# A change to a kernel

A Trainium2 kernel in Tile. Each change is traced through the code before it is run; then its result is given, and at the end why.

## The inputs

From the reference program:

~~~python
kernel_name = 'mk_seq_preln_d2_jaxref_r8_551a5b'
~~~

The reference program's inputs, by name, type and shape:

~~~text
L0_attn_x: float32 [4, 512, 128]
L0_attn_norm_m_w: float32 [128]
L0_attn_in_proj_w: float32 [512, 128]
L0_attn_conv_w: float32 [256, 1, 4]
L0_attn_conv_b: float32 [256]
L0_attn_x_proj_w: float32 [33, 256]
L0_attn_dt_w: float32 [256, 1]
L0_attn_dt_b: float32 [256]
L0_attn_A_log: float32 [256, 16]
L0_attn_D_skip: float32 [256]
L0_attn_out_proj_w: float32 [128, 256]
L0_attn_norm_attn_w: float32 [128]
L0_attn_q_w: float32 [128, 128]
L0_attn_k_w: float32 [64, 128]
L0_attn_v_w: float32 [64, 128]
L0_attn_o_w: float32 [128, 128]
L0_attn_norm_ffn_w: float32 [128]
L0_attn_gate_w: float32 [341, 128]
L0_attn_up_w: float32 [341, 128]
L0_attn_down_w: float32 [128, 341]
L0_ffn_W_fc: float32 [512, 128]
L0_ffn_ln_w: float32 [512]
L0_ffn_ln_b: float32 [512]
L0_ffn_W_proj: float32 [128, 512]
L1_attn_W_in: float32 [128, 512]
L1_attn_conv_w: float32 [4, 1, 256]
L1_attn_conv_b: float32 [256]
L1_attn_W_x: float32 [256, 96]
L1_attn_W_dt: float32 [64, 256]
L1_attn_b_dt: float32 [256]
L1_attn_A_log: float32 [256, 16]
L1_attn_D: float32 [256]
L1_attn_W_out: float32 [256, 128]
L1_ffn_router_w: float32 [128, 8]
L1_ffn_router_b: float32 [8]
L1_ffn_w1: float32 [8, 128, 1024]
L1_ffn_w2: float32 [8, 512, 128]
~~~

## The kernel

This version passes the check below.

~~~python
from contextlib import ExitStack
import concourse.bass as bass
import concourse.tile as tile
from concourse import mybir
from concourse._compat import with_exitstack
from concourse.masks import make_causal_mask, make_identity
F32 = mybir.dt.float32
I32 = mybir.dt.int32
BF16 = mybir.dt.bfloat16
U32 = mybir.dt.uint32
AF = mybir.ActivationFunctionType
ALU = mybir.AluOpType
AX = mybir.AxisListType
PSUM = bass.MemoryType.PSUM
DRAM = bass.MemoryType.DRAM
P = 128
B, T, D = 4, 512, 128
NT = T // P
INNER, NB = 256, 2
NS, KC = 16, 4
DTR1 = 64
HEADS, HD = 4, 32
FFN = 341
FCH = [(0, 128), (128, 128), (256, 85)]
HID, NHC = 512, 4
E, EF = 8, 512
NX = NT + E - 1
WX = 2 * EF + (EF // P) * D
NG = 2
SCALE = HD ** -0.5
NEG = -1e30
_WIDTHS = [
    ("norm_m", 1), ("norm_a", 1), ("norm_f", 1),
    ("cb0", NB), ("db0", NB), ("al0", NB * NS), ("ds0", NB),
    ("lnw", NHC), ("lnb", NHC),
    ("cb1", NB), ("db1", NB), ("al1", NB * NS), ("ds1", NB),
]
COLS, _at = {}, 0
for _n, _w in _WIDTHS:
    COLS[_n] = (_at, _w)
    _at += _w
NV = _at
class Net:
    def __init__(self, ctx, tc, a, out):
        self.tc, self.nc, self.a, self.out = tc, tc.nc, a, out
        pool = lambda name, bufs, **k: ctx.enter_context(tc.tile_pool(name=name, bufs=bufs, **k))
        self.const = pool("const", 1)
        self.tok = pool("tok", 2)
        self.feat = pool("feat", 2)
        self.scan = pool("scan", 2)
        self.small = pool("small", 2)
        self.p_mm = pool("p_mm", 3, space=PSUM)
        self.p_b = pool("p_b", 2, space=PSUM)
        self.p_y = pool("p_y", 1, space=PSUM)
        self.dram = pool("dram", 2, space=DRAM)
        self.x = [None] * B
    def c(self, name, shape, dtype=F32):
        return self.const.tile(shape, dtype, tag=name, name=name)
    def t4(self, name, bufs=None):
        return self.tok.tile([P, NT, D], F32, tag=name, name=name, bufs=bufs)
    def ft(self, name, shape, bufs=None, tag=None):
        return self.feat.tile(shape, F32, tag=tag or name, name=name, bufs=bufs)
    def big(self, name, shape):
        return self.ft(name, shape, tag="big")
    def mm(self, name):
        return self.p_mm.tile([P, T], F32, tag="mm", name=name)
    def mm4(self, name):
        return self.p_mm.tile([P, NT, D], F32, tag="mm", name=name)
    def sm(self, name, shape, bufs=None):
        return self.small.tile(shape, F32, tag=name, name=name, bufs=bufs)
    def vec(self, name):
        at, w = COLS[name]
        return self.vecs[:, at:at + w]
    def load(self, name, shape, view=None):
        t = self.c(f"w_{name}", shape)
        self.nc.sync.dma_start(out=t, in_=self.a[name] if view is None else view)
        return t
    def rows(self, name, chunks):
        w = self.a[name].shape[1]
        return self.load(name, [P, chunks, w], self.a[name].rearrange("(c p) n -> p c n", p=P))
    def setup(self):
        nc = self.nc
        self.load_x(0)
        self.vecs = self.load("vecs", [P, NV])
        self.taps, self.wz, self.step, self.wbc, self.neg_a = [], [], [], [], []
        self.projections(0, "in_proj_t", 1)
        self.ident = self.c("ident", [P, P])
        make_identity(nc, self.ident)
        self.causal = self.c("causal", [P, P])
        make_causal_mask(nc, self.causal, mask_val=NEG)
        self.nhalf = self.c("nhalf", [P, NT])
        nc.gpsimd.memset(self.nhalf, -0.5)
        self.ones = self.c("ones", [P, P])
        nc.gpsimd.memset(self.ones, 1.0)
        self.index = self.c("index", [P, NT, E])
        nc.gpsimd.iota(
            self.index, pattern=[[0, NT], [1, E]], base=-E, channel_multiplier=0,
            allow_small_or_imprecise_dtypes=True,
        )
        for layer in range(2):
            ex = self.c(f"expa{layer}", [P, NB * NS])
            nc.scalar.activation(ex, self.vec(f"al{layer}"), AF.Exp)
            na = self.c(f"nega{layer}", [P, NB * NS])
            nc.vector.tensor_scalar(na, ex, -1.0, None, ALU.mult)
            self.neg_a.append(na)
        pick = self.c("pick", [96, NS])
        nc.vector.tensor_tensor(pick, self.ident[:96, 0:NS], self.ident[:96, 32:32 + NS], ALU.add)
        nc.vector.tensor_tensor(pick, pick, self.ident[:96, 64:64 + NS], ALU.add)
        self.sel = self.c("sel", [96, NS, P], BF16)
        nc.vector.tensor_copy(self.sel, pick.unsqueeze(2).to_broadcast([96, NS, P]))
        self.xpad = []
        for k in range(2):
            t = self.c(f"xpad{k}", [P, KC - 1 + T])
            nc.gpsimd.memset(t[:, 0:KC - 1], 0.0)
            self.xpad.append(t)
        self.decay = []
        for k in range(3):
            t = self.c(f"decay{k}", [P, NG, T])
            nc.gpsimd.memset(t[:, :, 0:1], 0.0)
            self.decay.append(t)
        self.wout0 = self.rows("out_proj_t", NB)
        for b in range(1, B):
            self.load_x(b)
        self.wq = self.load("q_t", [D, D])
        self.wk = self.c("w_k_rep", [D, HEADS, HD])
        kt = self.a["k_t"]
        for h in range(HEADS):
            g = h // 2
            nc.sync.dma_start(out=self.wk[:, h, :], in_=kt[:, g * HD:(g + 1) * HD])
        self.wv = self.load("v_t", [D, 2 * HD])
        self.wo = self.load("o_t", [D, D])
        self.wg = self.load("gate_t", [D, FFN])
        self.wu = self.load("up_t", [D, FFN])
        self.wd = self.c("w_down", [P, len(FCH), D])
        for i, (f0, fn) in enumerate(FCH):
            nc.sync.dma_start(out=self.wd[:fn, i, :], in_=self.a["down_t"][f0:f0 + fn, :])
        raw = self.big("raw_fc", [D, HID])
        nc.sync.dma_start(out=raw, in_=self.a["fc_t"])
        self.wfc = self.ternary("fc", raw, [D, HID])
        raw = self.big("raw_pr", [P, NHC, D])
        nc.sync.dma_start(out=raw, in_=self.a["proj_t"].rearrange("(c p) n -> p c n", p=P))
        self.wpr = self.ternary("pr", raw, [P, NHC, D])
        self.projections(1, "win1", DTR1)
        self.wout1 = self.rows("wout1", NB)
        self.wr = self.load("router_w", [D, E])
        self.br = self.load("router_b", [P, E], self.a["router_b"].partition_broadcast(P))
        self.before = self.c("before", [P, P], BF16)
        nc.gpsimd.memset(self.before, 1.0)
        nc.gpsimd.affine_select(
            out=self.before, in_=self.before, pattern=[[1, P]], compare_op=ALU.is_gt,
            fill=0.0, base=0, channel_multiplier=-1,
        )
        self.ones_b = self.c("ones_b", [P, P], BF16)
        nc.gpsimd.memset(self.ones_b, 1.0)
        self.steps_k = self.c("steps_k", [P, E, NT])
        nc.gpsimd.iota(
            self.steps_k, pattern=[[0, E], [P, NT]], base=0, channel_multiplier=0,
            allow_small_or_imprecise_dtypes=True,
        )
        self.slot = self.c("slot", [P, NX, E])
        nc.gpsimd.iota(
            self.slot, pattern=[[1, NX], [0, E]], base=0, channel_multiplier=0,
            allow_small_or_imprecise_dtypes=True,
        )
        zero = self.big("zero", [P, NX, D])
        nc.gpsimd.memset(zero, 0.0)
        self.sorted = []
        for k in range(2):
            d = self.dram.tile([NX * P, D], F32, tag=f"sorted{k}", name=f"sorted{k}", bufs=1)
            nc.sync.dma_start(out=d.rearrange("(j p) d -> p j d", p=P), in_=zero)
            self.sorted.append(d)
    def projections(self, layer, win, dtr):
        nc = self.nc
        self.wz.append(self.load(f"z{layer}", [D, INNER], self.a[win][:, INNER:]))
        wx = self.ft("raw_in", [D, INNER], tag="pr", bufs=4)
        nc.sync.dma_start(out=wx, in_=self.a[win][:, :INNER])
        row = self.big("raw_cw", [P, KC, INNER])
        nc.sync.dma_start(
            out=row.rearrange("p k n -> p (k n)"), in_=self.a["cw_rows"][layer].partition_broadcast(P)
        )
        w = self.c(f"taps{layer}", [P, KC, INNER])
        nc.vector.tensor_tensor(w, row, wx.unsqueeze(1).to_broadcast([P, KC, INNER]), ALU.mult)
        self.taps.append(w)
        bc = self.ft("raw_bc", [P, NB, 2 * NS], tag="qT", bufs=1)
        nc.sync.dma_start(out=bc, in_=self.a[f"bc{layer}"].rearrange("(c p) n -> p c n", p=P))
        w = self.c(f"wbc{layer}", [P, NB, P])
        nc.gpsimd.memset(w, 0.0)
        for k in range(3):
            nc.gpsimd.tensor_copy(w[:, :, 32 * k:32 * k + NS], bc[:, :, 0:NS])
        nc.gpsimd.tensor_copy(w[:, :, 96:96 + NS], bc[:, :, NS:2 * NS])
        self.wbc.append(w)
        down = self.ft("raw_down", [DTR1, INNER], tag="pr", bufs=4)
        up = self.ft("raw_up", [DTR1, INNER], tag="pr", bufs=4)
        nc.sync.dma_start(out=down[:dtr], in_=self.a[f"down{layer}"])
        nc.sync.dma_start(out=up[:dtr], in_=self.a[f"up{layer}"])
        ps = self.mm("step_ps").rearrange("p (c n) -> p c n", c=NB)
        for c in range(NB):
            nc.tensor.matmul(
                ps[:, c, :], lhsT=down[:dtr, c * P:(c + 1) * P], rhs=up[:dtr], start=True, stop=True
            )
        w = self.c(f"step{layer}", [P, NB, INNER])
        nc.scalar.copy(w, ps)
        self.step.append(w)
    def ternary(self, name, raw, shape):
        nc = self.nc
        col = self.c(f"abs_{name}", [P, 1])
        nc.vector.tensor_reduce(
            col, raw, AX.X if len(shape) == 2 else AX.XY, ALU.add, apply_absolute_value=True
        )
        ps = self.mm(f"abs_ps_{name}")
        nc.tensor.matmul(ps[:, 0:1], lhsT=self.ones, rhs=col, start=True, stop=True)
        thr = self.c(f"thr_{name}", [P, 1])
        nc.vector.tensor_scalar(thr, ps[:, 0:1], 0.5 / (D * HID), 0.5e-6, ALU.mult, ALU.add)
        nthr = self.c(f"nthr_{name}", [P, 1])
        nc.vector.tensor_scalar(nthr, thr, -1.0, None, ALU.mult)
        low = self.big(f"low_{name}", shape)
        nc.vector.tensor_scalar(low, raw, nthr, None, ALU.is_lt)
        w = self.c(f"tern_{name}", shape)
        nc.vector.scalar_tensor_tensor(w, raw, thr, low, ALU.is_gt, ALU.subtract)
        return w
    def load_x(self, b):
        self.x[b] = self.tok.tile([P, NT, D], F32, tag="x", name=f"x_{b}", bufs=B)
        self.nc.sync.dma_start(out=self.x[b], in_=self.a["x"][b].rearrange("(t p) d -> p t d", p=P))
    def rstd(self, name, var, eps):
        nc = self.nc
        ve = self.sm("ve", [P, NT], bufs=4)
        nc.gpsimd.tensor_scalar(ve, var, eps, None, ALU.add)
        r = self.sm("r", [P, NT], bufs=4)
        nc.gpsimd.tensor_tensor(r, ve, self.nhalf, ALU.pow)
        return r
    def moments(self, name, parts):
        nc = self.nc
        mv = self.sm("mv", [P, NT, 2], bufs=4)
        for t, part in enumerate(parts):
            st = self.sm("st", [P, 6], bufs=4)
            nc.vector.bn_stats(st, part)
            nc.vector.bn_aggr(mv[:, t, :], st)
        return mv
    def layernorm(self, name, x):
        nc = self.nc
        mv = self.moments(name, [x[:, t, :] for t in range(NT)])
        r = self.rstd(name, mv[:, :, 1], 1e-5)
        y = self.t4("h", bufs=3) if name == "in" else self.t4("ln")
        for t in range(NT):
            nc.vector.tensor_scalar(
                y[:, t, :], x[:, t, :], mv[:, t, 0:1], r[:, t:t + 1], ALU.subtract, ALU.mult
            )
        return y
    def rmsnorm(self, name, x):
        nc = self.nc
        ss = self.sm("ss", [P, NT], bufs=4)
        y = self.t4("ln")
        for t in range(NT):
            nc.scalar.activation(y[:, t, :], x[:, t, :], AF.Square, scale=D ** -0.5, accum_out=ss[:, t:t + 1])
        r = self.rstd(name, ss, 1e-6)
        for t in range(NT):
            nc.vector.tensor_scalar(y[:, t, :], x[:, t, :], r[:, t:t + 1], None, ALU.mult)
        return y
    def transposed(self, x, scale=None, to=None):
        nc = self.nc
        ps = self.mm("tp")
        for t in range(NT):
            nc.tensor.transpose(ps[:, t * P:(t + 1) * P], x[:, t, :], self.ident)
        y = self.ft("xT", [P, T]) if to is None else to
        if scale is None:
            nc.scalar.copy(y, ps)
        else:
            nc.scalar.activation(y, ps, AF.Identity, scale=scale)
        return y
    def front(self, b, layer, x, scale=None):
        nc = self.nc
        cb, db = (self.vec(f"{n}{layer}") for n in ("cb", "db"))
        taps, wz, step = self.taps[layer], self.wz[layer], self.step[layer]
        self.fronts += 1
        xpad = self.xpad[self.fronts % 2]
        xT = self.transposed(x, scale, to=xpad[:, KC - 1:])
        yield
        xs = self.ft("xs", [P, NB, T])
        for c in range(NB):
            ps = self.mm("conv_ps")
            for k in range(KC):
                nc.tensor.matmul(
                    ps, lhsT=taps[:, k, c * P:(c + 1) * P], rhs=xpad[:, k:k + T],
                    start=(k == 0), stop=(k == KC - 1),
                )
            nc.scalar.activation(xs[:, c, :], ps, AF.Silu, bias=cb[:, c:c + 1])
            yield
        sz = self.ft("sz", [P, NB, T])
        for c in range(NB):
            ps = self.mm("z_ps")
            nc.tensor.matmul(
                ps, lhsT=wz[:, c * P:(c + 1) * P], rhs=xT, start=True, stop=True
            )
            nc.scalar.activation(sz[:, c, :], ps, AF.Silu)
        yield
        ps = self.mm("bc_ps")
        for c in range(NB):
            nc.tensor.matmul(
                ps, lhsT=self.wbc[layer][:, c, :], rhs=xs[:, c, :], start=(c == 0), stop=(c == NB - 1)
            )
        crow = self.ft("crow", [P, T], tag="f", bufs=5)
        nc.scalar.copy(crow[96:96 + NS, :], ps[96:96 + NS, :])
        cd = self.dram.tile([NS, T], F32, tag="cd", name="cd")
        nc.sync.dma_start(out=cd, in_=crow[96:96 + NS, :])
        parts = self.feat.tile([96, T], BF16, tag="parts", name="parts")
        rest = self.ft("rest", [96, T], tag="f", bufs=5)
        nc.scalar.copy(parts, ps[0:96, :])
        for lo, hi in ((32, 64), (64, 96)):
            nc.vector.tensor_tensor(rest[lo:hi, :], ps[lo:hi, :], parts[lo:hi, :], ALU.subtract)
            nc.vector.tensor_copy(parts[lo:hi, :], rest[lo:hi, :])
        nc.vector.tensor_tensor(parts[64:96, :], rest[64:96, :], parts[64:96, :], ALU.subtract)
        yield
        delta = self.ft("delta", [P, NB, T])
        du = self.ft("du", [P, NB, T])
        half = []
        for c in range(NB):
            v, e = self.ft("sp_v", [P, T], tag="f", bufs=5), self.ft("sp_e", [P, T], tag="f", bufs=5)
            ps = self.mm("dl_ps")
            for i in range(NB):
                nc.tensor.matmul(
                    ps, lhsT=step[:, i, c * P:(c + 1) * P], rhs=xs[:, i, :],
                    start=(i == 0), stop=(i == NB - 1),
                )
            nc.scalar.activation(v, ps, AF.Identity, bias=db[:, c:c + 1])
            nc.scalar.activation(e, ps, AF.Abs, bias=db[:, c:c + 1])
            half.append((v, e))
        yield
        for c, (v, e) in enumerate(half):
            nc.scalar.activation(e, e, AF.Exp, scale=-1.0)
        for c, (v, e) in enumerate(half):
            ln = self.ft("sp_l", [P, T], tag="f", bufs=5)
            nc.scalar.activation(ln, e, AF.Ln, bias=1.0)
            nc.vector.scalar_tensor_tensor(v, v, 0.0, e, ALU.max, ALU.add)
            nc.gpsimd.tensor_tensor(ln, ln, e, ALU.subtract)
            nc.vector.scalar_tensor_tensor(e, e, -0.5, e, ALU.mult, ALU.mult)
            nc.vector.scalar_tensor_tensor(ln, ln, 0.0, e, ALU.min, ALU.max)
            nc.gpsimd.tensor_tensor(delta[:, c, :], v, ln, ALU.add)
            nc.gpsimd.tensor_tensor(du[:, c, :], delta[:, c, :], xs[:, c, :], ALU.mult)
            yield
        self.m[b] = xs, sz, delta, du, parts, cd
    def scan_states(self, b, layer):
        nc = self.nc
        xs, sz, delta, du, parts, cd = self.m[b]
        ds, neg_a = self.vec(f"ds{layer}"), self.neg_a[layer]
        jobs = [(c, n) for c in range(NB) for n in range(0, NS, NG)]
        fed = {}
        def feed(k):
            c, n = jobs[k]
            b_n = self.p_b.tile([P, NG, T], F32, tag="b_n", name="b_n")
            for i in range(NG):
                nc.tensor.matmul(b_n[:, i, :], lhsT=self.sel[:, n + i, :], rhs=parts, start=True, stop=True)
            da = self.decay[k % 3]
            for i in range(NG):
                nc.scalar.activation(
                    da[:, i, 1:], delta[:, c, 1:], AF.Exp,
                    scale=neg_a[:, c * NS + n + i:c * NS + n + i + 1],
                )
            rep = self.scan.tile([P, NG, T], F32, tag="rep", name="rep", bufs=3)
            nc.sync.dma_start(
                out=rep.rearrange("p n t -> p (n t)"),
                in_=cd[n:n + NG, :].rearrange("n t -> (n t)").partition_broadcast(P),
            )
            fed[k] = b_n, da, rep
        def drain(k):
            c, n = jobs[k]
            if n == 0:
                y[c] = self.p_y.tile([P, T], F32, tag="y", name="y")
            hs = done[k]
            for i in range(NG):
                nc.tensor.matmul(
                    y[c], lhsT=self.ident, rhs=hs[:, i, :],
                    start=(n + i == 0), stop=(n + i == NS - 1),
                )
            if n + NG == NS:
                nc.vector.scalar_tensor_tensor(
                    xs[:, c, :], xs[:, c, :], ds[:, c:c + 1], y[c], ALU.mult, ALU.add
                )
        y, done = {}, {}
        feed(0)
        for k, (c, n) in enumerate(jobs):
            if k + 1 < len(jobs):
                feed(k + 1)
            b_n, da, rep = fed.pop(k)
            nc.vector.tensor_tensor(
                b_n, b_n, du[:, c, :].unsqueeze(1).to_broadcast([P, NG, T]), ALU.mult
            )
            hs = self.scan.tile([P, NG, T], F32, tag="hs", name="hs", bufs=4)
            nc.vector.tensor_tensor_scan(
                hs.rearrange("p n t -> p (n t)"), da.rearrange("p n t -> p (n t)"),
                b_n.rearrange("p n t -> p (n t)"), 0.0, ALU.mult, ALU.add,
            )
            nc.gpsimd.tensor_tensor(hs, hs, rep, ALU.mult)
            done[k] = hs
            if k >= 2:
                drain(k - 2)
            yield
        drain(len(jobs) - 2)
        drain(len(jobs) - 1)
    def back(self, b, layer):
        nc = self.nc
        xs, sz = self.m[b][:2]
        wout = self.wout0 if layer == 0 else self.wout1
        nc.gpsimd.tensor_tensor(xs, xs, sz, ALU.mult)
        po = self.mm4("out_ps")
        for t in range(NT):
            for c in range(NB):
                nc.tensor.matmul(
                    po[:, t, :], lhsT=xs[:, c, t * P:(t + 1) * P], rhs=wout[:, c, :],
                    start=(c == 0), stop=(c == NB - 1),
                )
        return po
    def front0(self, b):
        self.h[b] = self.layernorm("in", self.x[b])
        x = self.rmsnorm("m", self.h[b])
        yield
        yield from self.front(b, 0, x, self.vec("norm_m"))
    def scan0(self, b):
        yield from self.scan_states(b, 0)
    def back0(self, b):
        h = self.h[b]
        self.nc.vector.tensor_tensor(h, h, self.back(b, 0), ALU.add)
    def attention(self, b):
        nc = self.nc
        h = self.h[b]
        xT = self.transposed(self.rmsnorm("a", h), self.vec("norm_a"))
        qT = self.ft("qT", [P, T], bufs=1)
        ps = self.mm("q_ps")
        nc.tensor.matmul(ps, lhsT=self.wq, rhs=xT, start=True, stop=True)
        nc.scalar.mul(qT, ps, SCALE)
        kT = self.ft("kT", [P, T], bufs=1)
        ps = self.mm("k_ps")
        nc.tensor.matmul(ps, lhsT=self.wk.rearrange("p h d -> p (h d)"), rhs=xT, start=True, stop=True)
        nc.scalar.copy(kT, ps)
        v = self.ft("v", [P, NT, 2 * HD], bufs=1)
        ps = self.mm4("v_ps")
        for t in range(NT):
            nc.tensor.matmul(
                ps[:, t, :2 * HD], lhsT=xT[:, t * P:(t + 1) * P], rhs=self.wv, start=True, stop=True
            )
        nc.scalar.copy(v, ps[:, :, :2 * HD])
        yield
        oT = self.ft("oT", [P, T], bufs=1)
        for hd in range(HEADS):
            hp = slice(hd * HD, (hd + 1) * HD)
            probs = []
            for i in range(NT):
                nk = (i + 1) * P
                ps = self.mm("s_ps")
                nc.tensor.matmul(
                    ps[:, :nk], lhsT=qT[hp, i * P:nk], rhs=kT[hp, :nk], start=True, stop=True
                )
                nc.vector.tensor_tensor(ps[:, i * P:nk], ps[:, i * P:nk], self.causal, ALU.add)
                nm = self.sm("nm", [P, 1], bufs=4)
                nc.vector.tensor_reduce(nm, ps[:, :nk], AX.X, ALU.max, negate=True)
                pr = self.ft("pr", [P, T], bufs=4)
                s = self.sm("s", [P, 1], bufs=4)
                nc.scalar.activation(pr[:, :nk], ps[:, :nk], AF.Exp, bias=nm, accum_out=s)
                rs = self.sm("rs", [P, 1], bufs=4)
                nc.vector.reciprocal(rs, s)
                nc.vector.tensor_scalar(pr[:, :nk], pr[:, :nk], rs, None, ALU.mult)
                probs.append(pr)
                yield
            po = self.mm("o_ps")
            for j in range(NT):
                w = (NT - j) * P
                tp = self.mm("tp")
                for i in range(j, NT):
                    nc.tensor.transpose(
                        tp[:, (i - j) * P:(i - j + 1) * P], probs[i][:, j * P:(j + 1) * P], self.ident
                    )
                pT = self.ft("pT", [P, T])
                nc.scalar.copy(pT[:, :w], tp[:, :w])
                g = hd // 2
                nc.tensor.matmul(
                    po[hp, j * P:], lhsT=v[:, j, g * HD:(g + 1) * HD], rhs=pT[:, :w],
                    start=(j == 0), stop=(j == NT - 1),
                )
                yield
            nc.scalar.copy(oT[hp, :], po[hp, :])
        ps = self.mm4("oproj_ps")
        for t in range(NT):
            nc.tensor.matmul(
                ps[:, t, :], lhsT=oT[:, t * P:(t + 1) * P], rhs=self.wo, start=True, stop=True
            )
        nc.vector.tensor_tensor(h, h, ps, ALU.add)
        xT = self.transposed(self.rmsnorm("f", h), self.vec("norm_f"))
        hT = self.big("hT", [P, len(FCH), T])
        for i, (f0, fn) in enumerate(FCH):
            pg = self.mm("gate_ps")
            nc.tensor.matmul(pg[:fn, :], lhsT=self.wg[:, f0:f0 + fn], rhs=xT, start=True, stop=True)
            pu = self.mm("up_ps")
            nc.tensor.matmul(pu[:fn, :], lhsT=self.wu[:, f0:f0 + fn], rhs=xT, start=True, stop=True)
            sg = self.ft("sg", [P, T], tag="sa", bufs=3)
            nc.scalar.activation(sg[:fn, :], pg[:fn, :], AF.Silu)
            nc.vector.tensor_tensor(hT[:fn, i, :], sg[:fn, :], pu[:fn, :], ALU.mult)
        yield
        ps = self.mm4("down_ps")
        for t in range(NT):
            for i, (f0, fn) in enumerate(FCH):
                nc.tensor.matmul(
                    ps[:, t, :], lhsT=hT[:fn, i, t * P:(t + 1) * P], rhs=self.wd[:fn, i, :],
                    start=(i == 0), stop=(i == len(FCH) - 1),
                )
        nc.vector.tensor_tensor(h, h, ps, ALU.add)
        nc.gpsimd.tensor_tensor(self.x[b], self.x[b], h, ALU.add)
        yield
    def bitffn(self, b):
        nc = self.nc
        xT = self.transposed(self.layernorm("b", self.x[b]))
        g = self.big("gelu", [P, NT, HID])
        for t in range(NT):
            ps = self.mm("fc_ps")
            nc.tensor.matmul(ps, lhsT=xT[:, t * P:(t + 1) * P], rhs=self.wfc, start=True, stop=True)
            nc.scalar.activation(g[:, t, :], ps, AF.Gelu)
        yield
        mv = self.moments("h", [g[:, t, :] for t in range(NT)])
        r = self.rstd("h", mv[:, :, 1], 1e-5)
        for t in range(NT):
            nc.vector.tensor_scalar(
                g[:, t, :], g[:, t, :], mv[:, t, 0:1], r[:, t:t + 1], ALU.subtract, ALU.mult
            )
        gT = self.big("geluT", [P, NHC, T])
        lw, lb = self.vec("lnw"), self.vec("lnb")
        for c in range(NHC):
            tp = self.mm("tp")
            for t in range(NT):
                nc.tensor.transpose(tp[:, t * P:(t + 1) * P], g[:, t, c * P:(c + 1) * P], self.ident)
            nc.scalar.activation(
                gT[:, c, :], tp, AF.Identity, scale=lw[:, c:c + 1], bias=lb[:, c:c + 1]
            )
            yield
        ps = self.mm4("proj_ps")
        for t in range(NT):
            for c in range(NHC):
                nc.tensor.matmul(
                    ps[:, t, :], lhsT=gT[:, c, t * P:(t + 1) * P], rhs=self.wpr[:, c, :],
                    start=(c == 0), stop=(c == NHC - 1),
                )
        nc.vector.tensor_tensor(self.x[b], self.x[b], ps, ALU.add)
    def front1(self, b):
        x = self.layernorm("s", self.x[b])
        yield
        yield from self.front(b, 1, x)
    def scan1(self, b):
        yield from self.scan_states(b, 1)
    def back1(self, b):
        self.nc.vector.tensor_tensor(self.x[b], self.x[b], self.back(b, 1), ALU.add)
    def experts(self, b):
        nc = self.nc
        ln = self.layernorm("e", self.x[b])
        xT = self.transposed(ln)
        ps = self.mm4("router_ps")
        for t in range(NT):
            nc.tensor.matmul(
                ps[:, t, :E], lhsT=xT[:, t * P:(t + 1) * P], rhs=self.wr, start=True, stop=True
            )
        lg = self.sm("lg", [P, NT, E])
        nc.vector.tensor_tensor(lg, ps[:, :, :E], self.br.unsqueeze(1).to_broadcast([P, NT, E]), ALU.add)
        mx = self.sm("mx", [P, NT])
        nc.vector.tensor_reduce(mx, lg, AX.X, ALU.max)
        mxb = mx.unsqueeze(2).to_broadcast([P, NT, E])
        first = self.sm("first", [P, NT, E])
        nc.vector.tensor_tensor(first, lg, mxb, ALU.is_equal)
        nc.vector.tensor_tensor(first, first, self.index, ALU.mult)
        at = self.sm("at", [P, NT])
        nc.vector.tensor_reduce(at, first, AX.X, ALU.min)
        hot = self.sm("hot", [P, NT, E])
        nc.vector.tensor_tensor(hot, self.index, at.unsqueeze(2).to_broadcast([P, NT, E]), ALU.is_equal)
        nc.vector.tensor_tensor(lg, lg, mxb, ALU.subtract)
        nc.scalar.activation(lg, lg, AF.Exp)
        sum_e = self.sm("sum_e", [P, NT])
        nc.vector.tensor_reduce(sum_e, lg, AX.X, ALU.add)
        top = self.sm("top", [P, NT])
        nc.vector.reciprocal(top, sum_e)
        hb = self.small.tile([P, NT, E], BF16, tag="hot_b", name="hot_b")
        nc.vector.tensor_copy(hb, hot)
        rk = self.mm("rank_ps")[:, :NT * E].rearrange("p (t e) -> p t e", e=E)
        nc.tensor.matmul(rk, lhsT=self.before, rhs=hb, start=True, stop=False)
        for s in range(1, NT):
            nc.tensor.matmul(
                rk[:, s:, :], lhsT=self.ones_b, rhs=hb[:, :NT - s, :], start=False, stop=(s == NT - 1)
            )
        ct = self.mm("count_ps")[:, :E]
        for t in range(NT):
            nc.tensor.matmul(ct, lhsT=self.ones_b, rhs=hb[:, t, :], start=(t == 0), stop=(t == NT - 1))
        over = self.sm("over", [P, E, NT])
        nc.vector.tensor_tensor(over, ct.unsqueeze(2).to_broadcast([P, E, NT]), self.steps_k, ALU.is_gt)
        tiles = self.sm("tiles", [P, E])
        nc.vector.tensor_reduce(tiles, over, AX.X, ALU.add)
        end = self.sm("end", [P, E])
        nc.vector.tensor_tensor_scan(end, self.ones[:, :E], tiles, 0.0, ALU.mult, ALU.add)
        base = self.sm("base", [P, E])
        nc.vector.tensor_tensor(base, end, tiles, ALU.subtract)
        nc.vector.tensor_scalar(base, base, float(P), None, ALU.mult)
        at = self.sm("slot_of", [P, NT, E])
        nc.vector.tensor_tensor(at, base.unsqueeze(1).to_broadcast([P, NT, E]), rk, ALU.add)
        nc.vector.tensor_tensor(at, at, hot, ALU.mult)
        pos = self.sm("pos", [P, NT])
        nc.vector.tensor_reduce(pos, at, AX.X, ALU.add)
        posi = self.small.tile([P, NT], I32, tag="pos_i", name="pos_i")
        nc.vector.tensor_copy(posi, pos)
        past = self.sm("past", [P, NX, E])
        nc.vector.tensor_tensor(past, end.unsqueeze(1).to_broadcast([P, NX, E]), self.slot, ALU.is_le)
        own = self.sm("own", [P, NX])
        nc.vector.tensor_reduce(own, past, AX.X, ALU.add)
        nc.vector.tensor_scalar(own, own, float(E - 1), None, ALU.min)
        owni = self.small.tile([P, NX], I32, tag="own_i", name="own_i")
        nc.vector.tensor_copy(owni, own)
        srt = self.sorted[b % 2]
        for t in range(NT):
            nc.gpsimd.indirect_dma_start(
                out=srt, out_offset=bass.IndirectOffsetOnAxis(ap=posi[:, t:t + 1].bitcast(U32), axis=0),
                in_=ln[:, t, :], in_offset=None,
            )
        yield
        xg = self.big("xg", [P, NX, D])
        nc.sync.dma_start(out=xg, in_=srt.rearrange("(j p) d -> p j d", p=P))
        back = self.dram.tile([NX * P, D], F32, tag="back", name="back")
        for j in range(NX):
            e = nc.sync.value_load(owni[0:1, j:j + 1], min_val=0, max_val=E - 1)
            w = self.ft("w_x", [P, WX])
            nc.sync.dma_start(out=w, in_=self.a["wx_rows"][bass.ds(e, 1)].rearrange("o p n -> (o p) n"))
            tp = self.mm("tp")
            nc.tensor.transpose(tp[:, :P], xg[:, j, :], self.ident)
            xj = self.ft("xj", [P, P])
            nc.scalar.copy(xj, tp[:, :P])
            pa, pg = self.mm4("a_ps"), self.mm4("g_ps")
            for f in range(EF // P):
                nc.tensor.matmul(
                    pa[:, f, :], lhsT=w[:, f * P:(f + 1) * P], rhs=xj, start=True, stop=True
                )
            for f in range(EF // P):
                nc.tensor.matmul(
                    pg[:, f, :], lhsT=w[:, EF + f * P:EF + (f + 1) * P], rhs=xj, start=True, stop=True
                )
            sa = self.ft("sa", [P, EF // P, P], bufs=3)
            nc.scalar.activation(sa, pa, AF.Silu)
            nc.vector.tensor_tensor(sa, sa, pg, ALU.mult)
            ps = self.mm("w2_ps")
            for f in range(EF // P):
                nc.tensor.matmul(
                    ps[:, :D], lhsT=sa[:, f, :], rhs=w[:, 2 * EF + f * D:2 * EF + (f + 1) * D],
                    start=(f == 0), stop=(f == EF // P - 1),
                )
            yj = self.ft("yj", [P, D])
            nc.scalar.copy(yj, ps[:, :D])
            nc.sync.dma_start(out=back[j * P:(j + 1) * P, :], in_=yj)
            yield
        acc = self.t4("acc", bufs=1)
        for t in range(NT):
            nc.gpsimd.indirect_dma_start(
                out=acc[:, t, :], out_offset=None, in_=back,
                in_offset=bass.IndirectOffsetOnAxis(ap=posi[:, t:t + 1].bitcast(U32), axis=0),
            )
        nc.gpsimd.tensor_tensor(acc, acc, top.unsqueeze(2).to_broadcast([P, NT, D]), ALU.mult)
        nc.gpsimd.tensor_tensor(acc, acc, self.x[b], ALU.add)
        self.store(b, acc)
    def store(self, b, t):
        self.nc.sync.dma_start(out=self.out[b].rearrange("(t p) d -> p t d", p=P), in_=t)
    def dense(self, b):
        yield from self.attention(b)
        yield from self.bitffn(b)
    def run(self):
        self.h, self.m, self.fronts = [None] * B, [None] * B, 0
        self.setup()
        for _ in self.front0(0):
            pass
        order = [(0, 0), (0, 1), (0, 2), (1, 0), (0, 3), (1, 1), (1, 2), (1, 3)]
        scans, fronts = (self.scan0, self.scan1), (self.front0, self.front1)
        backs, after = (self.back0, self.back1), (self.dense, self.experts)
        for i, (layer, b) in enumerate(order):
            stages = [scans[layer](b)]
            if i > 0:
                l, r = order[i - 1]
                backs[l](r)
                stages.append(after[l](r))
            if i + 1 < len(order):
                l, r = order[i + 1]
                stages.append(fronts[l](r))
            together(*stages)
        self.back1(order[-1][1])
        together(self.experts(order[-1][1]))
def steps(g):
    return {"scan0": 17, "scan1": 17, "front0": 9, "front1": 9, "dense": 39, "experts": 13}[g.__name__]
def together(*stages):
    stages = [g for g in stages if g is not None]
    done = [0] * len(stages)
    while stages:
        i = min(range(len(stages)), key=lambda i: (done[i] + 0.5) / steps(stages[i]))
        done[i] += 1
        if next(stages[i], stages) is stages:
            del stages[i], done[i]
@with_exitstack
def tile_net(ctx: ExitStack, tc: tile.TileContext, a, out):
    Net(ctx, tc, a, out).run()
def _layout(i):
    import numpy as np
    g = {k: np.asarray(v) for k, v in i.items()}
    l0, f0, l1, f1 = "L0_attn_", "L0_ffn_", "L1_attn_", "L1_ffn_"
    def col(v):
        v = v.reshape(-1, P, *v.shape[1:])
        return np.swapaxes(v, 0, 1).reshape(P, -1)
    vecs = {
        "norm_m": col(g[l0 + "norm_m_w"]), "norm_a": col(g[l0 + "norm_attn_w"]),
        "norm_f": col(g[l0 + "norm_ffn_w"]),
        "cb0": col(g[l0 + "conv_b"]), "db0": col(g[l0 + "dt_b"]), "al0": col(g[l0 + "A_log"]),
        "ds0": col(g[l0 + "D_skip"]), "lnw": col(g[f0 + "ln_w"]), "lnb": col(g[f0 + "ln_b"]),
        "cb1": col(g[l1 + "conv_b"]),
        "db1": col(g[l1 + "b_dt"]), "al1": col(g[l1 + "A_log"]), "ds1": col(g[l1 + "D"]),
    }
    a = {
        "x": g[l0 + "x"],
        "vecs": np.concatenate([vecs[n] for n, _ in _WIDTHS], axis=1),
        "in_proj_t": g[l0 + "in_proj_w"].T, "bc0": g[l0 + "x_proj_w"][:2 * NS].T,
        "down0": g[l0 + "x_proj_w"][2 * NS:], "up0": g[l0 + "dt_w"].T, "out_proj_t": g[l0 + "out_proj_w"].T,
        "q_t": g[l0 + "q_w"].T, "k_t": g[l0 + "k_w"].T, "v_t": g[l0 + "v_w"].T,
        "o_t": g[l0 + "o_w"].T, "gate_t": g[l0 + "gate_w"].T, "up_t": g[l0 + "up_w"].T,
        "down_t": g[l0 + "down_w"].T, "fc_t": g[f0 + "W_fc"].T, "proj_t": g[f0 + "W_proj"].T,
        "win1": g[l1 + "W_in"], "bc1": g[l1 + "W_x"][:, DTR1:],
        "down1": g[l1 + "W_x"][:, :DTR1].T, "up1": g[l1 + "W_dt"],
        "wout1": g[l1 + "W_out"], "router_w": g[f1 + "router_w"], "router_b": g[f1 + "router_b"],
        "cw_rows": np.stack([g[l0 + "conv_w"][:, 0, :].T.reshape(-1), g[l1 + "conv_w"].reshape(-1)]),
        "wx_rows": np.concatenate(
            [g[f1 + "w1"], g[f1 + "w2"].reshape(E, EF // P, P, D).swapaxes(1, 2).reshape(E, P, -1)], axis=2
        ),
    }
    return {k: np.ascontiguousarray(v) for k, v in a.items()}
def kernel(**inputs):
    import concourse.bacc as bacc
    from concourse.bass_utils import run_bass_kernel_spmd
    nc = bacc.Bacc("TRN2", target_bir_lowering=False, num_devices=1)
    arrays = {f"in_{k}": v for k, v in _layout(inputs).items()}
    a = {
        k[3:]: nc.dram_tensor(k, v.shape, mybir.dt.from_np(v.dtype), kind="ExternalInput").ap()
        for k, v in arrays.items()
    }
    out = nc.dram_tensor("out", (B, T, D), F32, kind="ExternalOutput").ap()
    with tile.TileContext(nc) as tc:
        tile_net(tc, a, out)
    r = run_bass_kernel_spmd(nc, [arrays], core_ids=[0])
    return r.results[0]["out"]
~~~

## The check

Each version is built for the chip and then run in the instruction-level simulator with its race detector on. The run must end, and the outputs must be finite and agree with the reference within bounds. A version can fail by a data race, a semaphore race, a deadlock, NaN or inf, wrong values, a read of memory that it has not written, or a refusal by the build. The simulator fills memory that was never written with NaN and refuses most reads of bytes that still belong to an earlier tile. Tile gives a tile its slot at its first write; tiles of one tag take their slots in the order in which the code first writes them, while other ready work may be reordered; a deadlock over slots is found when the kernel is built. The race detector takes semaphore waits and drains, with what follows from them, as order. Queue order serves between TensorE's matmuls and transposes, except in the row-tile case below; on another engine it does not order a compute instruction's write after an earlier compute instruction's read, whatever the distance. It also counts as data races, when nothing orders them, two engines on one PSUM bank and 32-partition quadrant, reads included; two matmuls from different row tiles of one tiling mode into one bank and quadrant; and two Pool instructions in which different Q7 cores both read or both write the same 16 partitions, the cores being counted from each operand's start partition. A wait on an engine's compute instruction covers its earlier compute instructions. Most reads of SBUF or PSUM bytes last written under another tensor's name are refused, padding included.

## Change 1, to the kernel above

~~~diff
--- before.py
+++ after.py
@@ -1,4 +1,4 @@
-from contextlib import ExitStack
+from contextlib import ExitStack, nullcontext
 import concourse.bass as bass
 import concourse.tile as tile
 from concourse import mybir
@@ -62,6 +62,8 @@
         return self.feat.tile(shape, F32, tag=tag or name, name=name, bufs=bufs)
     def big(self, name, shape):
         return self.ft(name, shape, tag="big")
+    def behind(self, ins):
+        return nullcontext() if ins is None else self.tc.issue_after(ins.ins)
     def mm(self, name):
         return self.p_mm.tile([P, T], F32, tag="mm", name=name)
     def mm4(self, name):
@@ -98,10 +100,9 @@
             allow_small_or_imprecise_dtypes=True,
         )
         for layer in range(2):
-            ex = self.c(f"expa{layer}", [P, NB * NS])
-            nc.scalar.activation(ex, self.vec(f"al{layer}"), AF.Exp)
             na = self.c(f"nega{layer}", [P, NB * NS])
-            nc.vector.tensor_scalar(na, ex, -1.0, None, ALU.mult)
+            nc.scalar.activation(na, self.vec(f"al{layer}"), AF.Exp)
+            nc.vector.tensor_scalar(na, na, -1.0, None, ALU.mult)
             self.neg_a.append(na)
         pick = self.c("pick", [96, NS])
         nc.vector.tensor_tensor(pick, self.ident[:96, 0:NS], self.ident[:96, 32:32 + NS], ALU.add)
@@ -240,7 +241,7 @@
         nc = self.nc
         mv = self.moments(name, [x[:, t, :] for t in range(NT)])
         r = self.rstd(name, mv[:, :, 1], 1e-5)
-        y = self.t4("h", bufs=3) if name == "in" else self.t4("ln")
+        y = self.t4("h", bufs=4) if name == "in" else self.t4("ln")
         for t in range(NT):
             nc.vector.tensor_scalar(
                 y[:, t, :], x[:, t, :], mv[:, t, 0:1], r[:, t:t + 1], ALU.subtract, ALU.mult
@@ -271,8 +272,8 @@
         nc = self.nc
         cb, db = (self.vec(f"{n}{layer}") for n in ("cb", "db"))
         taps, wz, step = self.taps[layer], self.wz[layer], self.step[layer]
+        xpad = self.xpad[self.fronts % 2]
         self.fronts += 1
-        xpad = self.xpad[self.fronts % 2]
         xT = self.transposed(x, scale, to=xpad[:, KC - 1:])
         yield
         xs = self.ft("xs", [P, NB, T])
@@ -410,7 +411,8 @@
                 )
         return po
     def front0(self, b):
-        self.h[b] = self.layernorm("in", self.x[b])
+        with self.behind(self.backs.get(self.fronts - 2)):
+            self.h[b] = self.layernorm("in", self.x[b])
         x = self.rmsnorm("m", self.h[b])
         yield
         yield from self.front(b, 0, x, self.vec("norm_m"))
@@ -418,11 +420,13 @@
         yield from self.scan_states(b, 0)
     def back0(self, b):
         h = self.h[b]
-        self.nc.vector.tensor_tensor(h, h, self.back(b, 0), ALU.add)
+        self.backs[len(self.backs)] = self.nc.vector.tensor_tensor(h, h, self.back(b, 0), ALU.add)
     def attention(self, b):
         nc = self.nc
         h = self.h[b]
-        xT = self.transposed(self.rmsnorm("a", h), self.vec("norm_a"))
+        with self.behind(self.last_head):
+            x = self.rmsnorm("a", h)
+        xT = self.transposed(x, self.vec("norm_a"))
         qT = self.ft("qT", [P, T], bufs=1)
         ps = self.mm("q_ps")
         nc.tensor.matmul(ps, lhsT=self.wq, rhs=xT, start=True, stop=True)
@@ -439,16 +443,18 @@
             )
         nc.scalar.copy(v, ps[:, :, :2 * HD])
         yield
-        oT = self.ft("oT", [P, T], bufs=1)
+        oT = qT
+        turned = [None] * NT
         for hd in range(HEADS):
             hp = slice(hd * HD, (hd + 1) * HD)
             probs = []
             for i in range(NT):
                 nk = (i + 1) * P
                 ps = self.mm("s_ps")
-                nc.tensor.matmul(
-                    ps[:, :nk], lhsT=qT[hp, i * P:nk], rhs=kT[hp, :nk], start=True, stop=True
-                )
+                with self.behind(turned[i]):
+                    nc.tensor.matmul(
+                        ps[:, :nk], lhsT=qT[hp, i * P:nk], rhs=kT[hp, :nk], start=True, stop=True
+                    )
                 nc.vector.tensor_tensor(ps[:, i * P:nk], ps[:, i * P:nk], self.causal, ALU.add)
                 nm = self.sm("nm", [P, 1], bufs=4)
                 nc.vector.tensor_reduce(nm, ps[:, :nk], AX.X, ALU.max, negate=True)
@@ -465,7 +471,7 @@
                 w = (NT - j) * P
                 tp = self.mm("tp")
                 for i in range(j, NT):
-                    nc.tensor.transpose(
+                    turned[j] = nc.tensor.transpose(
                         tp[:, (i - j) * P:(i - j + 1) * P], probs[i][:, j * P:(j + 1) * P], self.ident
                     )
                 pT = self.ft("pT", [P, T])
@@ -476,7 +482,7 @@
                     start=(j == 0), stop=(j == NT - 1),
                 )
                 yield
-            nc.scalar.copy(oT[hp, :], po[hp, :])
+            self.last_head = nc.scalar.copy(oT[hp, :], po[hp, :])
         ps = self.mm4("oproj_ps")
         for t in range(NT):
             nc.tensor.matmul(
@@ -490,7 +496,7 @@
             nc.tensor.matmul(pg[:fn, :], lhsT=self.wg[:, f0:f0 + fn], rhs=xT, start=True, stop=True)
             pu = self.mm("up_ps")
             nc.tensor.matmul(pu[:fn, :], lhsT=self.wu[:, f0:f0 + fn], rhs=xT, start=True, stop=True)
-            sg = self.ft("sg", [P, T], tag="sa", bufs=3)
+            sg = self.ft("sg", [P, T], bufs=1)
             nc.scalar.activation(sg[:fn, :], pg[:fn, :], AF.Silu)
             nc.vector.tensor_tensor(hT[:fn, i, :], sg[:fn, :], pu[:fn, :], ALU.mult)
         yield
@@ -538,13 +544,15 @@
                 )
         nc.vector.tensor_tensor(self.x[b], self.x[b], ps, ALU.add)
     def front1(self, b):
-        x = self.layernorm("s", self.x[b])
+        with self.behind(self.backs.get(self.fronts - 2)):
+            x = self.layernorm("s", self.x[b])
         yield
         yield from self.front(b, 1, x)
     def scan1(self, b):
         yield from self.scan_states(b, 1)
     def back1(self, b):
-        self.nc.vector.tensor_tensor(self.x[b], self.x[b], self.back(b, 1), ALU.add)
+        x = self.x[b]
+        self.backs[len(self.backs)] = self.nc.vector.tensor_tensor(x, x, self.back(b, 1), ALU.add)
     def experts(self, b):
         nc = self.nc
         ln = self.layernorm("e", self.x[b])
@@ -613,29 +621,19 @@
                 in_=ln[:, t, :], in_offset=None,
             )
         yield
-        xg = self.big("xg", [P, NX, D])
-        nc.sync.dma_start(out=xg, in_=srt.rearrange("(j p) d -> p j d", p=P))
         back = self.dram.tile([NX * P, D], F32, tag="back", name="back")
-        for j in range(NX):
+        def load(j):
+            xg = self.ft("xg", [P, D], bufs=2)
+            nc.sync.dma_start(out=xg, in_=srt[j * P:(j + 1) * P, :])
             e = nc.sync.value_load(owni[0:1, j:j + 1], min_val=0, max_val=E - 1)
-            w = self.ft("w_x", [P, WX])
+            w = self.ft("w_x", [P, WX], bufs=2)
             nc.sync.dma_start(out=w, in_=self.a["wx_rows"][bass.ds(e, 1)].rearrange("o p n -> (o p) n"))
             tp = self.mm("tp")
-            nc.tensor.transpose(tp[:, :P], xg[:, j, :], self.ident)
+            nc.tensor.transpose(tp[:, :P], xg, self.ident)
             xj = self.ft("xj", [P, P])
             nc.scalar.copy(xj, tp[:, :P])
-            pa, pg = self.mm4("a_ps"), self.mm4("g_ps")
-            for f in range(EF // P):
-                nc.tensor.matmul(
-                    pa[:, f, :], lhsT=w[:, f * P:(f + 1) * P], rhs=xj, start=True, stop=True
-                )
-            for f in range(EF // P):
-                nc.tensor.matmul(
-                    pg[:, f, :], lhsT=w[:, EF + f * P:EF + (f + 1) * P], rhs=xj, start=True, stop=True
-                )
-            sa = self.ft("sa", [P, EF // P, P], bufs=3)
-            nc.scalar.activation(sa, pa, AF.Silu)
-            nc.vector.tensor_tensor(sa, sa, pg, ALU.mult)
+            return w, xj
+        def down(j, w, sa):
             ps = self.mm("w2_ps")
             for f in range(EF // P):
                 nc.tensor.matmul(
@@ -645,7 +643,29 @@
             yj = self.ft("yj", [P, D])
             nc.scalar.copy(yj, ps[:, :D])
             nc.sync.dma_start(out=back[j * P:(j + 1) * P, :], in_=yj)
+        ahead, last = load(0), None
+        for j in range(NX):
+            w, xj = ahead
+            pa = self.mm4("a_ps")
+            for f in range(EF // P):
+                nc.tensor.matmul(
+                    pa[:, f, :], lhsT=w[:, f * P:(f + 1) * P], rhs=xj, start=True, stop=True
+                )
+            sa = self.ft("sa", [P, EF // P, P], bufs=2)
+            nc.scalar.activation(sa, pa, AF.Silu)
+            pg = self.mm4("g_ps")
+            for f in range(EF // P):
+                nc.tensor.matmul(
+                    pg[:, f, :], lhsT=w[:, EF + f * P:EF + (f + 1) * P], rhs=xj, start=True, stop=True
+                )
+            nc.vector.tensor_tensor(sa, sa, pg, ALU.mult)
+            if last is not None:
+                down(j - 1, *last)
+            last = w, sa
+            if j + 1 < NX:
+                ahead = load(j + 1)
             yield
+        down(NX - 1, *last)
         acc = self.t4("acc", bufs=1)
         for t in range(NT):
             nc.gpsimd.indirect_dma_start(
@@ -660,36 +680,38 @@
     def dense(self, b):
         yield from self.attention(b)
         yield from self.bitffn(b)
+    def first(self, b):
+        self.back0(b)
+        yield from self.dense(b)
+    def second(self, b):
+        self.back1(b)
+        yield from self.experts(b)
     def run(self):
-        self.h, self.m, self.fronts = [None] * B, [None] * B, 0
+        self.h, self.m = [None] * B, [None] * B
+        self.fronts, self.backs, self.last_head = 0, {}, None
         self.setup()
         for _ in self.front0(0):
             pass
-        order = [(0, 0), (0, 1), (0, 2), (1, 0), (0, 3), (1, 1), (1, 2), (1, 3)]
-        scans, fronts = (self.scan0, self.scan1), (self.front0, self.front1)
-        backs, after = (self.back0, self.back1), (self.dense, self.experts)
-        for i, (layer, b) in enumerate(order):
-            stages = [scans[layer](b)]
-            if i > 0:
-                l, r = order[i - 1]
-                backs[l](r)
-                stages.append(after[l](r))
-            if i + 1 < len(order):
-                l, r = order[i + 1]
-                stages.append(fronts[l](r))
-            together(*stages)
-        self.back1(order[-1][1])
-        together(self.experts(order[-1][1]))
+        stages = []
+        for b in range(B):
+            stages += [(b, 1.0, self.scan0(b)), (B + b, 1.0, self.scan1(b))]
+            if b > 0:
+                stages.append((b - 1, 0.95, self.front0(b)))
+            stages.append((b + 1, 1.95, self.first(b)))
+            stages.append((b + 3, 0.95, self.front1(b)))
+            stages.append((b + B + 1, 1.0, self.second(b)))
+        issue(stages)
 def steps(g):
-    return {"scan0": 17, "scan1": 17, "front0": 9, "front1": 9, "dense": 39, "experts": 13}[g.__name__]
-def together(*stages):
-    stages = [g for g in stages if g is not None]
-    done = [0] * len(stages)
-    while stages:
-        i = min(range(len(stages)), key=lambda i: (done[i] + 0.5) / steps(stages[i]))
-        done[i] += 1
-        if next(stages[i], stages) is stages:
-            del stages[i], done[i]
+    return {
+        "scan0": 17, "scan1": 17, "front0": 9, "front1": 9, "first": 39, "second": 13,
+    }[g.__name__]
+def issue(stages):
+    due = [[at, long / steps(g), g] for at, long, g in stages]
+    while due:
+        s = min(due, key=lambda s: s[0])
+        s[0] += s[1]
+        if next(s[2], s) is s:
+            due.remove(s)
 @with_exitstack
 def tile_net(ctx: ExitStack, tc: tile.TileContext, a, out):
     Net(ctx, tc, a, out).run()
~~~

### Trace

1. The diff, hunk by hunk.
   - Import of `nullcontext`; new `behind`, which wraps `issue_after` and adds a NoSync edge.
   - `na` is filled by `Exp` and negated in place; tag `expa` goes.
   - Tag `h` goes from 3 to 4 bufs.
   - `xpad` is chosen before `fronts` is incremented.
   - `front0`, `front1`: the layernorm goes behind `backs.get(self.fronts - 2)`; `back0`, `back1` record their add.
   - `attention`: rmsnorm "a" goes behind `last_head`; `oT = qT`; score matmuls go behind `turned[i]`.
   - `sg` gets its own tag with 1 buf; `sa` goes to 2.
   - `experts`: `xg` is loaded per tile, `load(j + 1)` runs ahead, `down` runs one trip late.
   - `run`: stages are timed by `issue`, and `first` has length 1.95.

2. `na` in place: ScalarE writes `na`, VectorE reads and writes it, and the scans read it later. Tile tracks these accesses on one tile, and the operands are SBUF F32. This closes.

3. `xpad`: fronts still alternate between two tiles. Front f uses index f % 2 and front f-2 used the same tile. Column 0..2 zeros are written once for both in `setup`, and `transposed` writes only from column 3. Tile orders the overwrite behind the earlier matmuls. This closes.

4. `h`: four batches take four slots, so none is reused. `x` already has B slots.

5. Do the timed stages keep the data order in the trace? `scan0` has 16 yields, so 17 calls at b + i/17, the last at about b + 0.94, before `first(b)` at b + 1. `front` has 8 yields plus one before it, so 10 calls at 0.95/9; the last, which sets `self.m[b]`, falls at b - 0.05, before `scan0(b)`. `scan1(b)` at b + 4 follows `front1(b)`, which ends near b + 3.95, and `second(b)` at b + 5 follows it.

6. `first`: yields are 1 after `v`, 4 heads times 8 = 32, one after `hT`, one after the add to `x`, then in `bitffn` 1 and 4. That is 40 yields and 41 calls, while `steps` says 39. The table is only a pace, so 39 breaks nothing by itself; the step is 1.95/39, about 0.05. Call 41, which adds `proj_ps` into `x[b]`, is due at about b + 3.0, where `front1(b)` starts and reads `x[b]`. Could rounding put it late? 1.95/39 rounds to just under 0.05. From 1.0, the 20 sums up to 2 gain 4 units of 2^-52, then 20 sums above 2 lose 0.4 unit of 2^-51 each, ending 6 such units below 3. From 2, 3 and 4 all roundings go down. So call 41 comes first for every b, and values are kept.

7. The same pace shows which attentions overlap. `first(0)` starts at 1 and `first(1)` at 2. By time 2, `first(0)` has made calls of index 0 to 19. Index 20 is due at 2 plus 4 units of 2^-52, so call 0 of `first(1)` precedes it. Index 0 is the projections; indices 1 to 8 are head 0, 9 to 16 head 1, and 17 to 20 the four score trips of head 2. At the start of `first(1)`, head 2 trip i=3 and all of head 3 of batch 0 are still untraced. The old code never had two `dense` generators open together, since each `together` ran its stages out.

8. What does call 0 of `first(1)` ask for? After `back0(1)`, in one run without a yield:
   - `ps = self.mm("q_ps")`, then `nc.scalar.mul(qT, ps, SCALE)` into tag `qT`, `bufs=1`;
   - `ps = self.mm("k_ps")`, then `nc.scalar.copy(kT, ps)` into `kT`, `bufs=1`;
   - `ps = self.mm4("v_ps")`, then `nc.scalar.copy(v, ...)` into `v`, `bufs=1`.
   All three PSUM tiles are of tag `mm`, whose pool has `pool("p_mm", 3, space=PSUM)`.

9. Who holds the three SBUF slots? Batch 0's `qT` is read by `lhsT=qT[hp, i * P:nk]` in heads 2 and 3, and as `oT` is written per head and read by `oproj_ps` at index 33. Its `kT` is read by the same score matmuls, its `v` by the `po` matmuls through head 3. None can be released before those instructions run.

10. What do those instructions need? Head 2 trip 3 writes a new `s_ps`, then `o_ps` and four `tp`, all tag `mm`, all first written in the code after `q_ps`, `k_ps` and `v_ps` of batch 1. Tiles of one tag are first written in code order, so those three come before. Matmuls for them need only `xT` (tag of 2) and weights, so they fill three slots. Each is freed only by its ScalarE copy, and each copy waits for a 1-buf slot of batch 0. The fourth `mm` request, needed by batch 0 to finish, has no slot. That is a cycle: `q_ps` waits for old `qT`, old `qT` waits for `s_ps`, `s_ps` waits for an `mm` slot.

11. Does `with self.behind(self.last_head)` break it? At that point `last_head` is the copy of head 1 of batch 0, traced at index 17. That edge only puts the Square activations after head 1's copy, and leaves heads 2 and 3 behind in the `mm` order. It also points to head 1's copy, traced before batch 0's later `mm` tiles, so it cannot move `q_ps` after them. Can the scheduler run batch 0's `s_ps` first as ready work? The first-write order within `mm` forbids it. Nothing printed raises `qT`, `kT` or `v` above 1.

12. Other places. With `oT = qT`, head hd overwrites only `qT[hp, :]` after its score matmuls, and Tile orders the write behind the reads. `turned[i]` is an earlier transpose on the same engine, so that edge points backward. In `experts`, `w_x` has 2 slots: `down(j - 1)` is traced before `load(j + 1)`, so the slot is free in time; `xj` and `sa` likewise hold at most two. `xg` is written by DMA from `srt` before its transpose. PSUM still has 8 banks: 3 of `mm`, 2 `b_n` tiles of 2 banks, 1 `y`. New operands remain in memories their engines reach; the Trainium skill bars GpSimd from PSUM and no new line puts it there.

13. Weighing: values and memory close, including the narrow rounding of step 6. The cycle of step 10 arises from trace order and slot counts alone, so it does not depend on run-time speed, and it is met while slots are assigned. The forecast is a deadlock over slots, found at the build.

Verdict before the run: it deadlocks (chance of passing: 6 in 100).

### Result

The version deadlocked.

~~~text
DeadlockException: Deadlock detected!
Tile qT_1261 (needed by I-1264, InstActivation from kernel.py::433) is waiting for a slot of tag 'qT' (without tag= or offset=, a tile's tag is its name) of pool 'feat' (bufs=1); all of that tag's slots are held by qT_714.
Tile kT_1265 (needed by I-1268, InstTensorCopy from kernel.py::437) is waiting for a slot of tag 'kT' (without tag= or offset=, a tile's tag is its name) of pool 'feat' (bufs=1); all of that tag's slots are held by kT_718.
Tile s_ps_1330 (needed by I-1331, InstMatmult from kernel.py::455) is waiting for a slot of tag 'mm' of pool 'p_mm' (bufs=3); all of that tag's slots are held by k_ps_1266, q_ps_1262, v_ps_1270.
Tile v_1269 (needed by I-1275, InstTensorCopy from kernel.py::444) is waiting for a slot of tag 'v' (without tag= or offset=, a tile's tag is its name) of pool 'feat' (bufs=1); all of that tag's slots are held by v_722.
If the tiles on a line above must be live at the same time, raise bufs= for their tag or give some of them another tag.
  line 760, in kernel: with tile.TileContext(nc) as tc:
~~~

## Trying a fix

Steps 7 to 10 found this fault. qT_1261, kT_1265 and v_1269 wait for qT_714, kT_718 and v_722, while q_ps_1262, k_ps_1266 and v_ps_1270 fill `mm` before s_ps_1330. The length 1.95 in `run` opens `first(b + 1)` inside `attention(b)`; the denses must not overlap.

~~~diff
--- before.py
+++ after.py
@@ -698,5 +698,5 @@
             if b > 0:
                 stages.append((b - 1, 0.95, self.front0(b)))
-            stages.append((b + 1, 1.95, self.first(b)))
+            stages.append((b + 1, 0.95, self.first(b)))
             stages.append((b + 3, 0.95, self.front1(b)))
             stages.append((b + B + 1, 1.0, self.second(b)))
~~~

The last of the 41 calls falls at b + 1 + 40 * 0.95 / 39, about b + 1.974, before `first(b + 1)` at b + 2 and `front1(b)` at b + 3. Only one attention is then open, so each 1-buf slot and the `mm` order serve one batch, and `last_head` is head 3 of the previous batch. Slot counts stay the same. The remaining risk is a hidden fault in the untried `sg`, `oT`, expert or issue-order lines, or in SBUF space. Chance of passing: 77 in 100.

The patched version passed the check.

The run confirms that the deadlock is gone and that the check accepts the whole patched version, which was not run on a chip. The patch cures the fault for the check. It gives up the spread of a batch's dense part over two scans, and with it the overlap of `bitffn` with the next attention. That is more than the cause asks: the 1-buf tiles `qT`, `kT` and `v` are last used by call index 33 of `first`, so `bitffn` holds none of them, and only the attentions had to be kept apart. The `mm` order does not serve one batch alone either: `front0(b + 2)` is traced in the same span and takes `mm` tiles, but it waits for none of the 1-buf attention tiles. The new `sg`, `oT` and expert lines passed together; none was tested alone.

## Why change 1 failed

Tiles of one tag are first written in code order, as the check's statement says, so `mm` tiles of a later batch that can be freed only into 1-buf tags must not fill all three slots in front of the `mm` tiles that an earlier batch needs to free its 1-buf tiles. In the passing kernel the same `bufs=1` lines were safe because each `together(...)` ran its stages out before another `dense` opened.

On a chip. The build stops while the instructions are being ordered, so no program exists and nothing reaches a chip.

The trace in hindsight. The forecast of a deadlock was right. Steps 7 to 10 decided it and hold, and the 40 yields and 41 calls of step 6 recount correctly.

The result settles step 11's doubt, since the `last_head` edge did not break the cycle. It settles little about the other places in step 12, because the build stopped first. The patched version ran them, and the check found no fault there under its shorter pace.

To carry over. When a change lets two generators of the same stage overlap, list the tags whose slots, one or more, the first still holds in full at the call where the second starts, and check whether the second's PSUM tiles, freed only into those tags, fill a tag the first must still use.
